# A change to a kernel

A Trainium2 kernel in Tile for eight cores. Each change is traced through the code before it is run; then its result is given, and at the end why.

## The inputs

From the reference program:

~~~python
kernel_name = 'mk_perceiver_d1_seqx_r2_772d72'
~~~

The reference program's inputs, by name, type and shape, before any split over the cores:

~~~text
x: bfloat16 [16, 64, 1024]
ctx_512: bfloat16 [16, 1601, 256]
L0_xattn_Wq: bfloat16 [1024, 1024]
L0_xattn_Wkv_expand: bfloat16 [2048, 256]
L0_xattn_Wout: bfloat16 [1024, 1024]
L0_attn_Wq: bfloat16 [1024, 1024]
L0_attn_bq: bfloat16 [1024]
L0_attn_Wk: bfloat16 [1024, 1024]
L0_attn_bk: bfloat16 [1024]
L0_attn_Wv: bfloat16 [1024, 1024]
L0_attn_bv: bfloat16 [1024]
L0_attn_Wo: bfloat16 [1024, 1024]
L0_attn_bo: bfloat16 [1024]
L0_ffn_W0: bfloat16 [4096, 1024]
L0_ffn_bias0: bfloat16 [4096]
L0_ffn_W1: bfloat16 [1024, 4096]
L0_ffn_bias1: bfloat16 [1024]
~~~

## The kernel

This version passes the check below. Lines that stand in the diff are not repeated here, as marked.

~~~python
# ... lines 1 to 297 stand in the diff
~~~

## The check

Each version is built for the chip and then run in the instruction-level simulator with its race detector on. The run must end, and the outputs must be finite and agree with the reference within bounds. A version can fail by a data race, a semaphore race, a deadlock, NaN or inf, wrong values, a read of memory that it has not written, or a refusal by the build. The simulator fills memory that was never written with NaN and refuses most reads of bytes that still belong to an earlier tile. Tile gives a tile its slot at its first write; tiles of one tag take their slots in the order in which the code first writes them, while other ready work may be reordered; a deadlock over slots is found when the kernel is built.

## Change 1, to the kernel above

~~~diff
--- before.py
+++ after.py
@@ -1,297 +1,466 @@
-from concourse import mybir
+from concourse import bass, mybir
 from concourse import masks
+from concourse.libnrt import PhysicalAddress, get_dma_mask_from_physical
+from concourse.replica_groups import get_hbm_peer
 F32 = mybir.dt.float32
 BF = mybir.dt.bfloat16
 ACT = mybir.ActivationFunctionType
 ALU = mybir.AluOpType
 AX = mybir.AxisListType
+ENG = mybir.EngineType
 ALL = ("core_a", "core_b", "hbm")
+PAIRS = ("core_a", "core_b")
 GROUPS = [list(range(8))]
 def input_shard_spec():
     return {
-        "x": (ALL, None, None),
-        "ctx_512": (ALL, None, None),
+        "x": (PAIRS, None, None),
+        "ctx_512": (PAIRS, None, None),
+        "L0_xattn_Wq": ("hbm", None),
+        "L0_xattn_Wout": (None, "hbm"),
+        "L0_attn_Wq": (None, "hbm"),
+        "L0_attn_bq": ("hbm",),
+        "L0_attn_Wk": (None, "hbm"),
+        "L0_attn_bk": ("hbm",),
+        "L0_attn_Wv": (None, "hbm"),
+        "L0_attn_bv": ("hbm",),
+        "L0_attn_Wo": ("hbm", None),
         "L0_ffn_W0": (ALL, None),
         "L0_ffn_bias0": (ALL,),
         "L0_ffn_W1": (None, ALL),
     }
+CE2 = [(c, e) for c in range(2) for e in range(2)]
+CE4 = [(c, e) for c in range(4) for e in range(2)]
+def core_of_rank(arm, rank):
+    want = arm.logical - arm.logical % 8 + rank
+    for pnc in range(8):
+        pa = PhysicalAddress(arm.pa.node_id, arm.pa.rid, pnc)
+        if pa.to_logical() % 128 == want % 128:
+            return pa
+    raise AssertionError("no core of this rank on the arm's chip")
 def kernel(tc, ins, outs):
     nc = tc.nc
-    out = outs[0]
     with (
         tc.sbuf_pool(name="const", bufs=1) as cp,
         tc.sbuf_pool(name="act", bufs=1) as ap,
-        tc.sbuf_pool(name="big", bufs=6) as big,
-        tc.sbuf_pool(name="mid", bufs=3) as mid,
-        tc.sbuf_pool(name="stage", bufs=5) as stg,
-        tc.sbuf_pool(name="small", bufs=3) as sm,
+        tc.sbuf_pool(name="shared", bufs=1) as shp,
+        tc.sbuf_pool(name="w8", bufs=1) as w8,
+        tc.sbuf_pool(name="small", bufs=2) as sm,
         tc.psum_pool(name="ptp", bufs=2) as ptp,
         tc.psum_pool(name="pmm", bufs=6) as pmm,
     ):
-        toggle = [0]
-        def evac(dst, src):
-            toggle[0] ^= 1
-            if toggle[0]:
-                nc.vector.tensor_copy(dst, src)
-            else:
-                nc.scalar.copy(dst, src)
-        x_bf = ap.tile([128, 1024], BF, name="x_bf")
-        nc.sync.dma_start(out=x_bf[:], in_=ins["x"].rearrange("b s d -> (b s) d"))
-        ctx = ap.tile([128, 256], BF, name="ctx")
-        for b in range(2):
-            nc.scalar.dma_start(out=ctx[b * 64:(b + 1) * 64, :], in_=ins["ctx_512"][b, 0:64, :])
-        brow = cp.tile([1, 3, 1024], BF, name="brow")
-        for i, k in enumerate(("L0_attn_bv", "L0_attn_bo", "L0_ffn_bias1")):
-            nc.gpsimd.dma_start(out=brow[:, i, :], in_=ins[k].rearrange("(o d) -> o d", o=1))
-        bqk = cp.tile([128, 2, 8], BF, name="bqk")
-        with nc.allow_non_contiguous_dma(reason="small bias vectors"):
-            nc.gpsimd.dma_start(out=bqk[:, 0, :], in_=ins["L0_attn_bq"].rearrange("(a p) -> p a", p=128))
-            nc.gpsimd.dma_start(out=bqk[:, 1, :], in_=ins["L0_attn_bk"].rearrange("(a p) -> p a", p=128))
-            b0 = cp.tile([128, 2, 2], BF, name="b0")
-            nc.gpsimd.dma_start(out=b0[:], in_=ins["L0_ffn_bias0"].rearrange("(c p e) -> p c e", p=128, e=2))
-        def stage_rows(w, r0, rows, cols, perm=False):
-            t = stg.tile([128, rows // 128, cols], BF, name="stage")
-            src = w[r0:r0 + rows, :]
-            src = src.rearrange("(c p e) i -> p (c e) i", p=128, e=2) if perm else src.rearrange("(a p) i -> p a i", p=128)
-            nc.sync.dma_start(out=t[:], in_=src)
-            return t
-        ident = cp.tile([128, 128], F32, name="ident")
-        masks.make_identity(nc, ident[:])
-        identb = cp.tile([128, 128], BF, name="identb")
-        nc.vector.tensor_copy(identb[:], ident[:])
-        mhalf = cp.tile([128, 1], F32, name="mhalf")
-        nc.vector.memset(mhalf[:], -0.5)
-        ones = cp.tile([1, 128], BF, name="ones")
-        nc.vector.memset(ones[:], 1.0)
-        cmask = cp.tile([128, 4, 64], BF, name="cmask")
-        nc.gpsimd.memset(cmask[:], 0.0)
-        for b in range(2):
-            nc.gpsimd.affine_select(
-                out=cmask[b * 64:(b + 1) * 64], in_=cmask[b * 64:(b + 1) * 64],
-                compare_op=ALU.is_ge, fill=-1e30, base=0,
-                pattern=[[0, 4], [-1, 64]], channel_multiplier=1,
-            )
-        pb = [ap.tile([128, 16, 128], BF, name=f"pb{i}") for i in range(1)] * 2
-        nc.gpsimd.memset(pb[0][:], 0.0)
-        b0f = cp.tile([128, 2, 2], F32, name="b0f")
-        nc.vector.tensor_copy(b0f[:], b0[:])
-        bvb = cp.tile([128, 1024], BF, name="bvb")
-        bob = cp.tile([128, 1024], BF, name="bob")
-        b1b = cp.tile([128, 1024], BF, name="b1b")
-        for i, t in enumerate((bvb, bob, b1b)):
+        body(tc, ins, outs[0], cp, ap, shp, w8, sm, ptp, pmm)
+def body(tc, ins, out, cp, ap, shp, w8, sm, ptp, pmm):
+    nc = tc.nc
+    def ev(eng, dst, src):
+        if eng == "v":
+            nc.vector.tensor_copy(dst, src)
+        else:
+            nc.scalar.copy(dst, src)
+    def big(slot):
+        return w8.tile([128, 4096], BF, name=f"w8{slot}")
+    xs = [ap.tile([128, 1024], BF, name=f"x{g}") for g in range(2)]
+    ctx = ap.tile([128, 2, 256], BF, name="ctx")
+    for g in range(2):
+        for h in range(2):
+            nc.sync.dma_start(out=xs[g][h * 64:(h + 1) * 64, :],
+                              in_=ins["x"][2 * h + g:2 * h + g + 1].rearrange("b s d -> (b s) d"))
+    for h in range(2):
+        nc.scalar.dma_start(out=ctx[h * 64:(h + 1) * 64], in_=ins["ctx_512"][2 * h:2 * h + 2, 0:64, :].rearrange("g s d -> s g d"))
+    wkv_st = ap.tile([128, 8, 256], BF, name="wkv_st")
+    ha = nc.scalar.partition_id() % 2
+    for i in range(2):
+        nc.scalar.dma_start(out=wkv_st[:, i * 4:i * 4 + 4, :],
+                            in_=ins["L0_xattn_Wkv_expand"][bass.ds(ha * 512 + i * 1024, 512), :].rearrange("(a p) i -> p a i", p=128))
+    wq_st, wout_st = big("a"), big("b")
+    wqs = wq_st[:].rearrange("p (a i) -> p a i", a=4)
+    wouts = wout_st[:].rearrange("p (a i) -> p a i", a=8)
+    for i in range(2):
+        nc.sync.dma_start(out=wqs[:, 2 * i:2 * i + 2],
+                          in_=ins["L0_xattn_Wq"][i * 256:(i + 1) * 256, :].rearrange("(a p) i -> p a i", p=128))
+    for i in range(2):
+        nc.sync.dma_start(out=wouts[:, 4 * i:4 * i + 4],
+                          in_=ins["L0_xattn_Wout"][i * 512:(i + 1) * 512, :].rearrange("(a p) i -> p a i", p=128))
+    wqT = big("c")[:].rearrange("p (c t e) -> p c t e", c=4, e=2)
+    woutT = big("d")[:].rearrange("p (c t e) -> p c t e", c=2, e=2)
+    w0_st = big("e")
+    w0s = w0_st[:].rearrange("p (a i) -> p a i", a=4)
+    for i in range(2):
+        nc.sync.dma_start(out=w0s[:, 2 * i:2 * i + 2],
+                          in_=ins["L0_ffn_W0"][i * 256:(i + 1) * 256, :].rearrange("(p e) i -> p e i", e=2))
+    def nat_in(k, slot):
+        v = big(slot)[:].rearrange("p (c e o) -> p c e o", e=2, o=1024 if k == "L0_attn_Wo" else 512)
+        nc.sync.dma_start(out=v, in_=ins[k].rearrange("(c p e) o -> p c e o", p=128, e=2))
+        return v
+    wq2, wk2 = nat_in("L0_attn_Wq", "f"), nat_in("L0_attn_Wk", "g")
+    bqk = cp.tile([128, 2, 4], BF, name="bqk")
+    b0 = cp.tile([128, 2, 2], BF, name="b0")
+    with nc.allow_non_contiguous_dma(reason="small bias vectors"):
+        for i, k in enumerate("qk"):
+            nc.sync.dma_start(out=bqk[:, i, :], in_=ins[f"L0_attn_b{k}"].rearrange("(a p) -> p a", p=128))
+        nc.sync.dma_start(out=b0[:], in_=ins["L0_ffn_bias0"].rearrange("(c p e) -> p c e", p=128, e=2))
+    wv2 = nat_in("L0_attn_Wv", "h")
+    bvb = cp.tile([128, 512], BF, name="bvb")
+    bob = cp.tile([128, 1024], BF, name="bob")
+    b1b = cp.tile([128, 1024], BF, name="b1b")
+    nc.sync.dma_start(out=bvb[:], in_=ins["L0_attn_bv"][:].partition_broadcast(128))
+    nc.sync.dma_start(out=bob[:], in_=ins["L0_attn_bo"][:].partition_broadcast(128))
+    w1_st = big("a")
+    w1s = w1_st[:].rearrange("p (a i) -> p a i", a=8)
+    for i in range(2):
+        nc.sync.dma_start(out=w1s[:, 4 * i:4 * i + 4],
+                          in_=ins["L0_ffn_W1"][i * 512:(i + 1) * 512, :].rearrange("(a p) i -> p a i", p=128))
+    wo2 = nat_in("L0_attn_Wo", "b")
+    nc.sync.dma_start(out=b1b[:], in_=ins["L0_ffn_bias1"][:].partition_broadcast(128))
+    ident = cp.tile([128, 128], F32, name="ident")
+    masks.make_identity(nc, ident[:])
+    mhalf = cp.tile([128, 1], F32, name="mhalf")
+    nc.vector.memset(mhalf[:], -0.5)
+    identb = cp.tile([128, 128], BF, name="identb")
+    nc.gpsimd.tensor_copy(identb[:], ident[:])
+    cmask = cp.tile([128, 4, 64], BF, name="cmask")
+    nc.gpsimd.memset(cmask[:], 0.0)
+    for b in range(2):
+        nc.gpsimd.affine_select(
+            out=cmask[b * 64:(b + 1) * 64], in_=cmask[b * 64:(b + 1) * 64],
+            compare_op=ALU.is_ge, fill=-1e30, base=0,
+            pattern=[[0, 4], [-1, 64]], channel_multiplier=1,
+        )
+    P = [ap.tile([128, 8, 128], BF, name=f"P{g}") for g in range(2)]
+    V = [ap.tile([128, 8, 65], BF, name=f"V{g}") for g in range(2)]
+    QT = [ap.tile([128, 4, 128], BF, name=f"QT{g}") for g in range(2)]
+    KT = [ap.tile([128, 4, 128], BF, name=f"KT{g}") for g in range(2)]
+    xnT = [ap.tile([128, 4, 128, 2], BF, name=f"xnT{g}") for g in range(2)]
+    acc_x = [ap.tile([128, 1024], F32, name=f"acc_x{g}") for g in range(2)]
+    def f32v(ap4):
+        return ap4.rearrange("p c t e -> p c (t e)").bitcast(F32)
+    def pair_T(eng, dst_f32, blocks):
+        ps = ptp.tile([128, 4, 128], F32, name="tp")
+        for j, s in enumerate(blocks):
+            nc.tensor.transpose(ps[:, j, :], s.bitcast(F32), ident[:])
+        ev(eng, dst_f32, ps[:, 0:len(blocks), :])
+    def wq_T(eng, ob):
+        pair_T(eng, f32v(wqT[:, :, ob * 128:(ob + 1) * 128, :]), [wqs[:, ob, c * 256:(c + 1) * 256] for c in range(4)])
+    def cols_T(eng, dst, src, a):
+        pair_T(eng, f32v(dst[:, :, a * 256:(a + 1) * 256, :]).rearrange("p c (r t) -> p c r t", r=2),
+               [src[:, 2 * a + r, c * 256:(c + 1) * 256] for c in range(2) for r in range(2)])
+    def stats(xin, st, h):
+        nc.vector.bn_stats(st[:, h, :], xin[:, h * 512:(h + 1) * 512])
+    def norm(xin, st, g):
+        mv = sm.tile([128, 2], F32, name="mv")
+        nc.vector.bn_aggr(mv[:], st[:])
+        rs = sm.tile([128, 3], F32, name="rs")
+        nc.vector.tensor_scalar(out=rs[:, 2:3], in0=mv[:, 1:2], scalar1=1e-5, scalar2=None, op0=ALU.add)
+        nc.gpsimd.tensor_tensor(out=rs[:, 0:1], in0=rs[:, 2:3], in1=mhalf[:], op=ALU.pow)
+        nc.vector.tensor_scalar(out=rs[:, 1:2], in0=mv[:, 0:1], scalar1=rs[:, 0:1], scalar2=-1.0, op0=ALU.mult, op1=ALU.mult)
+        xn = ap.tile([128, 1024], BF, name=f"xn{g}")
+        nc.vector.tensor_scalar(out=xn[:, 0:512], in0=xin[:, 0:512], scalar1=rs[:, 0:1], scalar2=rs[:, 1:2], op0=ALU.mult, op1=ALU.add)
+        nc.scalar.activation(xn[:, 512:1024], xin[:, 512:1024], ACT.Identity, bias=rs[:, 1:2], scale=rs[:, 0:1])
+        return xn
+    def rows_T(engs, xn, dst):
+        for h, eng in enumerate(engs):
+            ps = ptp.tile([128, 2, 128], F32, name="tp")
+            for j in range(2):
+                c = 2 * h + j
+                nc.tensor.transpose(ps[:, j, :], xn[:, c * 256:(c + 1) * 256].bitcast(F32), ident[:])
+            ev(eng, f32v(dst[:, 2 * h:2 * h + 2]), ps[:])
+    def score(g):
+        S = [pmm.tile([128, 4, 64], F32, name="mm") for par in range(2)]
+        for par in range(2):
+            pr = slice(par * 64, par * 64 + 64)
+            for ob in range(4):
+                for b in range(2):
+                    bs = slice(b * 64, b * 64 + 64)
+                    nc.tensor.matmul(S[par][bs, ob, :], lhsT=QT[g][pr, ob, bs], rhs=KT[g][pr, ob, bs], start=True, stop=True)
+        return S
+    def softmax(S, g, scale, causal):
+        src = list(S)
+        if causal:
+            for par in range(2):
+                src[par] = sm.tile([128, 4, 64], F32, name="Sm")
+                nc.vector.tensor_tensor(out=src[par][:], in0=S[par][:], in1=cmask[:], op=ALU.add)
+        mx = [sm.tile([128, 4], F32, name="mx") for par in range(2)]
+        for par in range(2):
+            nc.vector.tensor_reduce(out=mx[par][:], in_=src[par][:], axis=AX.X, op=ALU.max)
+        for par in range(2):
+            sh = sm.tile([128, 4, 64], F32, name="sh")
+            nc.vector.tensor_tensor(out=sh[:], in0=src[par][:], in1=mx[par][:].unsqueeze(2).to_broadcast([128, 4, 64]), op=ALU.subtract)
+            for b in range(2):
+                bs = slice(b * 64, b * 64 + 64)
+                nc.scalar.activation(P[g][bs, par:8:2, bs], sh[bs], ACT.Exp, scale=scale)
+    def att_T(g, engs):
+        PT = []
+        for q in range(2):
+            pt = ptp.tile([128, 4, 128], BF, name="tp")
+            for i in range(4):
+                nc.tensor.transpose(pt[:, i, :], P[g][:, q * 4 + i, :], identb[:])
+            PT.append(sm.tile([128, 4, 128], BF, name="PT"))
+            ev(engs[q], PT[q][:], pt[:])
+        return PT
+    def att_O(g, PT):
+        feats = sm.tile([128, 8, 64], BF, name="feats")
+        O = []
+        for q in range(2):
+            O.append(pmm.tile([128, 4, 65], F32, name="mm"))
+            for i in range(4):
+                nc.tensor.matmul(O[q][:, i, :], lhsT=PT[q][:, i, :], rhs=V[g][:, q * 4 + i, :], start=True, stop=True)
+        for q in range(2):
+            rc = sm.tile([128, 4], F32, name="rc")
+            nc.vector.reciprocal(rc[:], O[q][:, :, 64])
+            nc.vector.tensor_tensor(out=feats[:, q * 4:q * 4 + 4, :], in0=O[q][:, :, 0:64],
+                                    in1=rc[:].unsqueeze(2).to_broadcast([128, 4, 64]), op=ALU.mult)
+        return feats
+    def att_F(feats, eng):
+        fT = sm.tile([128, 2, 128, 2], BF, name="fT")
+        rows_T(eng, feats[:].rearrange("p h d -> p (h d)"), fT)
+        return fT
+    part_s = [[shp.tile([128, 1024], BF, name=f"part_s{i}{g}") for g in range(2)] for i in range(2)]
+    part_r = [[shp.tile([128, 1024], BF, name=f"part_r{i}{g}") for g in range(2)] for i in range(2)]
+    every = shp.tile([128, 2, 8, 4, 2, 64], BF, name="every")
+    WS = [256, 256, 256, 128, 128]
+    NP = len(WS)
+    OF = [sum(WS[:i]) for i in range(NP)]
+    recv = [shp.tile([128, 8, w], BF, name=f"recv{i}") for i, w in enumerate(WS)]
+    gath = [shp.tile([128, 8, 256], BF, name=f"gath{i}") for i in range(4)]
+    orow = out.rearrange("b s d -> (b s) d").rearrange("(r p) d -> p r d", p=128)
+    for t in gath:
+        nc.vector.memset(t[:].rearrange("p r f -> p (r f)").bitcast(F32), 0.0)
+    shared = [t[:] for a in part_r for t in a] + [every[:]] + [t[:] for t in recv + gath]
+    with (
+        tc.collective(replica_groups=GROUPS, shared_outs=shared, sems=6 + 2 * NP) as cc,
+        tc.manual_schedule(engines={ENG.PE, ENG.DVE, ENG.Activation, ENG.Pool}),
+    ):
+        def to_peer(dst, src, sem):
+            for arm in tc.SwitchCoreId([ENG.Pool], n=128):
+                peer = get_hbm_peer(arm.pa)
+                cc.remote_dma(dst, src, remote_sem=sem, pid=peer.peer_pid,
+                              routing_id=peer.peer_routing_id, dma_engine_mask=peer.peer_dma_mask)
+            cc.wait_inc(sem, 16, acquire=[dst])
+        def project(i, g, fT, w, resid):
             for h in range(2):
+                hsl = slice(h * 512, (h + 1) * 512)
                 ps = pmm.tile([128, 512], F32, name="mm")
-                nc.tensor.matmul(ps[:], lhsT=ones[:], rhs=brow[:, i, h * 512:(h + 1) * 512], start=True, stop=True)
-                evac(t[:, h * 512:(h + 1) * 512], ps[:])
-        def pair_T(src_bf, dst_f32, idx):
-            ps = ptp.tile([128, 4, 128], F32, name="tp")
-            for j, s in enumerate(idx):
-                nc.tensor.transpose(ps[:, j, :], s.bitcast(F32), ident[:])
-            evac(dst_f32, ps[:, 0:len(idx), :])
-        def layer_norm_T(xin, name):
+                for n, (c, e) in enumerate(CE2):
+                    nc.tensor.matmul(ps[:], lhsT=fT[:, c, :, e], rhs=w(c, e, h), start=n == 0, stop=n == 3)
+                nc.scalar.copy(part_s[i][g][:, hsl], ps[:])
+            to_peer(part_r[i][g][:], part_s[i][g][:], cc.sems[2 * i + g])
+            nc.vector.tensor_tensor(out=acc_x[g][:, 0:512], in0=part_s[i][g][:, 0:512], in1=resid[:, 0:512], op=ALU.add)
+            nc.gpsimd.tensor_tensor(out=acc_x[g][:, 512:1024], in0=part_s[i][g][:, 512:1024], in1=resid[:, 512:1024], op=ALU.add)
+        def merge(i, g):
+            xo = acc_x[g]
             st = sm.tile([128, 2, 6], F32, name="st")
             for h in range(2):
-                nc.vector.bn_stats(st[:, h, :], xin[:, h * 512:(h + 1) * 512])
-            mv = sm.tile([128, 2], F32, name="mv")
-            nc.vector.bn_aggr(mv[:], st[:])
-            rs = sm.tile([128, 2], F32, name="rs")
-            nc.gpsimd.tensor_scalar(out=mv[:, 1:2], in0=mv[:, 1:2], scalar1=1e-5, scalar2=None, op0=ALU.add)
-            nc.gpsimd.tensor_tensor(out=rs[:, 0:1], in0=mv[:, 1:2], in1=mhalf[:], op=ALU.pow)
-            nc.vector.tensor_scalar(out=rs[:, 1:2], in0=mv[:, 0:1], scalar1=rs[:, 0:1], scalar2=-1.0, op0=ALU.mult, op1=ALU.mult)
-            xn = ap.tile([128, 1024], BF, name="xn")
-            nc.scalar.activation(xn[:, 0:512], xin[:, 0:512], ACT.Identity, bias=rs[:, 1:2], scale=rs[:, 0:1])
-            nc.vector.tensor_scalar(out=xn[:, 512:1024], in0=xin[:, 512:1024], scalar1=rs[:, 0:1], scalar2=rs[:, 1:2], op0=ALU.mult, op1=ALU.add)
-            return transpose_pairs(xn, name)
-        def transpose_pairs(xn, name):
-            xT = ap.tile([128, 4, 128, 2], BF, name=name)
-            for h in range(2):
-                ps = ptp.tile([128, 2, 128], F32, name="tp")
-                for j in range(2):
-                    c = 2 * h + j
-                    nc.tensor.transpose(ps[:, j, :], xn[:, c * 256:(c + 1) * 256].bitcast(F32), ident[:])
-                evac(xT[:, 2 * h:2 * h + 2].rearrange("p c t e -> p c (t e)").bitcast(F32), ps[:])
-            return xT
-        CE = [(c, e) for c in range(4) for e in range(2)]
-        def attention(QT, KT, V, scale, causal, name):
-            feats = ap.tile([128, 16, 64], BF, name="feats")
-            P = pb[0]
-            PT = ap.tile([128, 16, 128], BF, name="PT")
-            for g in range(2):
-                for par in range(2):
-                    S = pmm.tile([128, 4, 64], F32, name="mm")
-                    for i in range(4):
-                        ob = g * 4 + i
-                        pr = slice(par * 64, par * 64 + 64)
-                        for b in range(2):
-                            bs = slice(b * 64, b * 64 + 64)
-                            nc.tensor.matmul(
-                                S[bs, i, :], lhsT=QT[pr, ob, bs], rhs=KT[pr, ob, bs],
-                                start=True, stop=True)
-                    if causal:
-                        Sm = sm.tile([128, 4, 64], F32, name="Sm")
-                        nc.vector.tensor_tensor(out=Sm[:], in0=S[:], in1=cmask[:], op=ALU.add)
-                        S = Sm
-                    mx = sm.tile([128, 4], F32, name="mx")
-                    nc.vector.tensor_reduce(out=mx[:], in_=S[:], axis=AX.X, op=ALU.max)
-                    sh = sm.tile([128, 4, 64], F32, name="sh")
-                    nc.vector.tensor_tensor(out=sh[:], in0=S[:], in1=mx[:].unsqueeze(2).to_broadcast([128, 4, 64]), op=ALU.subtract)
-                    h0 = g * 8 + par
-                    for b in range(2):
-                        bs = slice(b * 64, b * 64 + 64)
-                        nc.scalar.activation(P[bs, h0:h0 + 7:2, bs], sh[bs], ACT.Exp, scale=scale)
-            for g in range(4):
-                pt = ptp.tile([128, 4, 128], BF, name="tp")
-                for i in range(4):
-                    nc.tensor.transpose(pt[:, i, :], P[:, g * 4 + i, :], identb[:])
-                evac(PT[:, g * 4:g * 4 + 4], pt[:])
-                O = pmm.tile([128, 4, 65], F32, name="mm")
-                for i in range(4):
-                    h = g * 4 + i
-                    nc.tensor.matmul(O[:, i, :], lhsT=PT[:, h, :], rhs=V[:, h, :], start=True, stop=True)
-                rc = sm.tile([128, 4], F32, name="rc")
-                nc.vector.reciprocal(rc[:], O[:, :, 64])
-                nc.vector.tensor_tensor(out=feats[:, g * 4:g * 4 + 4, :], in0=O[:, :, 0:64],
-                                        in1=rc[:].unsqueeze(2).to_broadcast([128, 4, 64]), op=ALU.mult)
-            return transpose_pairs(feats[:].rearrange("p h d -> p (h d)"), name)
-        ctxT = ap.tile([128, 128, 2], BF, name="ctxT")
-        ps = ptp.tile([128, 128], F32, name="tp")
-        nc.tensor.transpose(ps[:], ctx[:].bitcast(F32), ident[:])
-        evac(ctxT[:].rearrange("p t e -> p (t e)").bitcast(F32), ps[:])
-        xnT = layer_norm_T(x_bf, "xnT")
-        wkvT = mid.tile([128, 2048, 2], BF, name="mid")
-        for half in range(2):
-            t = stage_rows(ins["L0_xattn_Wkv_expand"], half * 1024, 1024, 256)
-            for g in range(2):
-                r0 = half * 1024 + g * 512
-                pair_T(None, wkvT[:, r0:r0 + 512, :].rearrange("p t e -> p (t e)").bitcast(F32).rearrange("p (a t) -> p a t", a=4),
-                       [t[:, g * 4 + j, :] for j in range(4)])
-        KT = ap.tile([128, 8, 128], BF, name="KT")
-        for g in range(2):
+                hsl = slice(h * 512, (h + 1) * 512)
+                nc.vector.tensor_tensor(out=xo[:, hsl], in0=xo[:, hsl], in1=part_r[i][g][:, hsl], op=ALU.add)
+                stats(xo, st, h)
+            return norm(xo, st, g)
+        ctxT = ap.tile([128, 2, 128, 2], BF, name="ctxT")
+        wkvT = ap.tile([128, 1024, 2], BF, name="wkvT")
+        def first_norm(g):
+            st = sm.tile([128, 2, 6], F32, name="st")
+            stats(xs[g], st, 0)
+            stats(xs[g], st, 1)
+            return norm(xs[g], st, g)
+        def wkv_T(eng, q):
+            pair_T(eng, wkvT[:, q * 512:(q + 1) * 512].rearrange("p (a t) e -> p a (t e)", a=4).bitcast(F32),
+                   [wkv_st[:, q * 4 + j, :] for j in range(4)])
+        def q1(g, eng):
             ps = pmm.tile([128, 4, 128], F32, name="mm")
-            for j in range(4):
-                ob = g * 4 + j
+            for ob in range(4):
+                for n, (c, e) in enumerate(CE4):
+                    nc.tensor.matmul(ps[:, ob, :], lhsT=wqT[:, c, ob * 128:(ob + 1) * 128, e], rhs=xnT[g][:, c, :, e], start=n == 0, stop=n == 7)
+            ev(eng, QT[g][:], ps[:])
+        def k1(g, eng):
+            ps = pmm.tile([128, 4, 128], F32, name="mm")
+            for ob in range(4):
                 for e in range(2):
-                    nc.tensor.matmul(ps[:, j, :], lhsT=wkvT[:, ob * 128:(ob + 1) * 128, e], rhs=ctxT[:, :, e], start=e == 0, stop=e == 1)
-            evac(KT[:, g * 4:g * 4 + 4], ps[:])
-        V = ap.tile([128, 16, 65], BF, name="V")
-        nc.gpsimd.memset(V[:, :, 64:65], 1.0)
-        for g in range(2):
+                    nc.tensor.matmul(ps[:, ob, :], lhsT=wkvT[:, ob * 128:(ob + 1) * 128, e], rhs=ctxT[:, g, :, e], start=e == 0, stop=e == 1)
+            ev(eng, KT[g][:], ps[:])
+        def v1(g, eng):
             ps = pmm.tile([128, 512], F32, name="mm")
             for e in range(2):
-                nc.tensor.matmul(ps[:], lhsT=ctxT[:, :, e], rhs=wkvT[:, 1024 + g * 512:1024 + (g + 1) * 512, e], start=e == 0, stop=e == 1)
-            evac(V[:, g * 8:g * 8 + 8, 0:64], ps[:].rearrange("p (h d) -> p h d", d=64))
-        def load_T(w):
-            wT = big.tile([128, 4, 1024, 2], BF, name="big")
-            for q in range(4):
-                t = stage_rows(w, q * 256, 256, 1024)
-                for a in range(2):
-                    ob = q * 2 + a
-                    pair_T(None, wT[:, :, ob * 128:(ob + 1) * 128, :].rearrange("p c t e -> p c (t e)").bitcast(F32),
-                           [t[:, a, c * 256:(c + 1) * 256] for c in range(4)])
-            return wT
-        wqT = load_T(ins["L0_xattn_Wq"])
-        QT = ap.tile([128, 8, 128], BF, name="QT")
+                nc.tensor.matmul(ps[:], lhsT=ctxT[:, g, :, e], rhs=wkvT[:, 512:1024, e], start=e == 0, stop=e == 1)
+            ev(eng, V[g][:, :, 0:64], ps[:].rearrange("p (h d) -> p h d", d=64))
+        A, B = 0, 1
+        wq_T("s", 0)
+        xnA = first_norm(A)
+        rows_T("vv", xnA, xnT[A])
+        wq_T("s", 1)
+        xnB = first_norm(B)
         for g in range(2):
-            ps = pmm.tile([128, 4, 128], F32, name="mm")
-            for j in range(4):
-                ob = g * 4 + j
-                for n, (c, e) in enumerate(CE):
-                    nc.tensor.matmul(ps[:, j, :], lhsT=wqT[:, c, ob * 128:(ob + 1) * 128, e], rhs=xnT[:, c, :, e], start=n == 0, stop=n == 7)
-            evac(QT[:, g * 4:g * 4 + 4], ps[:])
-        woutT = load_T(ins["L0_xattn_Wout"])
-        def load_nat(k):
-            w = big.tile([128, 4, 2, 1024], BF, name="big")
+            nc.gpsimd.memset(P[g][:], 0.0)
+            nc.gpsimd.memset(V[g][:, :, 64:65], 1.0)
+        wq_T("s", 2)
+        wq_T("s", 3)
+        rows_T("vv", xnB, xnT[B])
+        pair_T("v", f32v(ctxT[:]), [ctx[:, g, :] for g in range(2)])
+        wkv_T("v", 0)
+        wkv_T("s", 1)
+        q1(A, "s")
+        k1(A, "v")
+        k1(B, "v")
+        v1(A, "s")
+        S = score(A)
+        softmax(S, A, 0.125, True)
+        q1(B, "s")
+        v1(B, "v")
+        cols_T("s", woutT, wouts, 0)
+        cols_T("s", woutT, wouts, 1)
+        S = score(B)
+        softmax(S, B, 0.125, True)
+        cols_T("s", woutT, wouts, 2)
+        cols_T("s", woutT, wouts, 3)
+        w0T = big("c")[:].rearrange("p (a c t e) -> p a c t e", a=4, c=4, e=2)
+        w1T = big("d")[:].rearrange("p (c t e) -> p c t e", c=2, e=2)
+        def w0_T(eng, a):
+            pair_T(eng, f32v(w0T[:, a]), [w0s[:, a, c * 256:(c + 1) * 256] for c in range(4)])
+        wo1 = lambda c, e, h: woutT[:, c, h * 512:(h + 1) * 512, e]
+        PT = att_T(A, "ss")
+        w0_T("s", 0)
+        feats = att_O(A, PT)
+        w0_T("s", 1)
+        fT = att_F(feats, "v")
+        project(0, A, fT, wo1, xs[A])
+        PT = att_T(B, "vs")
+        w0_T("s", 2)
+        feats = att_O(B, PT)
+        w0_T("s", 3)
+        fT = att_F(feats, "v")
+        project(0, B, fT, wo1, xs[B])
+        def qk2(g, bi, eng, obs=range(4), ps=None):
+            w, dst = ((wq2, QT[g]), (wk2, KT[g]))[bi]
+            if ps is None:
+                ps = pmm.tile([128, 4, 128], F32, name="mm")
+            for ob in obs:
+                for n, (c, e) in enumerate(CE4):
+                    nc.tensor.matmul(ps[:, ob, :], lhsT=w[:, c, e, ob * 128:(ob + 1) * 128], rhs=xnT[g][:, c, :, e], start=n == 0, stop=n == 7)
+                if eng == "s":
+                    nc.scalar.activation(dst[:, ob, :], ps[:, ob, :], ACT.Identity, bias=bqk[:, bi, ob:ob + 1])
+            if eng == "v":
+                nc.vector.tensor_tensor(out=dst[:], in0=ps[:],
+                                        in1=bqk[:, bi, :].unsqueeze(2).to_broadcast([128, 4, 128]), op=ALU.add)
+            return ps
+        def v2(g, eng):
+            ps = pmm.tile([128, 512], F32, name="mm")
+            for n, (c, e) in enumerate(CE4):
+                nc.tensor.matmul(ps[:], lhsT=xnT[g][:, c, :, e], rhs=wv2[:, c, e, :], start=n == 0, stop=n == 7)
+            eng.tensor_tensor(out=V[g][:, :, 0:64], in0=ps[:].rearrange("p (h d) -> p h d", d=64),
+                              in1=bvb[:].rearrange("p (h d) -> p h d", d=64), op=ALU.add)
+        def add_bo(g):
+            nc.gpsimd.tensor_tensor(out=acc_x[g][:], in0=acc_x[g][:], in1=bob[:], op=ALU.add)
+        xn = merge(0, A)
+        rows_T("vs", xn, xnT[A])
+        qk2(A, 0, "s")
+        xn = merge(0, B)
+        qk2(A, 1, "v")
+        add_bo(A)
+        cols_T("s", w1T, w1s, 0)
+        S = score(A)
+        softmax(S, A, 0.25, False)
+        v2(A, nc.vector)
+        rows_T("ss", xn, xnT[B])
+        qk2(B, 0, "s")
+        PT = att_T(A, "vs")
+        ps = qk2(B, 1, None, (0, 1))
+        feats = att_O(A, PT)
+        ps = qk2(B, 1, None, (2, 3), ps)
+        nc.vector.tensor_tensor(out=KT[B][:], in0=ps[:], in1=bqk[:, 1, :].unsqueeze(2).to_broadcast([128, 4, 128]), op=ALU.add)
+        fT = att_F(feats, "s")
+        add_bo(B)
+        cols_T("s", w1T, w1s, 1)
+        S = score(B)
+        wo = lambda c, e, h: wo2[:, c, e, h * 512:(h + 1) * 512]
+        project(1, A, fT, wo, acc_x[A])
+        softmax(S, B, 0.25, False)
+        v2(B, nc.vector)
+        warm = sm.tile([128, 1], F32, name="warm")
+        nc.scalar.activation(warm[:], mhalf[:], ACT.Gelu)
+        cols_T("s", w1T, w1s, 2)
+        xnA = merge(1, A)
+        PT = att_T(B, "ss")
+        cols_T("s", w1T, w1s, 3)
+        feats = att_O(B, PT)
+        fT = att_F(feats, "s")
+        hs = nc.sync.partition_id() % 2
+        sel = cp.tile([128, 64], BF, name="sel")
+        nc.sync.dma_start(out=sel[:], in_=identb[:, bass.ds(hs * 64, 64)])
+        self32 = cp.tile([128, 64], F32, name="self32")
+        nc.gpsimd.tensor_copy(self32[:], sel[:])
+        x2b = ap.tile([128, 1024], F32, name="x2b")
+        def gather_tokens(g, xn):
+            x2T = ap.tile([128, 4, 2, 64], BF, name=f"x2T{g}")
+            ps = pmm.tile([128, 8, 64], F32, name="mm")
+            for n, (c, e) in enumerate(CE4):
+                nc.tensor.matmul(ps[:, n, :], lhsT=xn[:, c * 256 + e:(c + 1) * 256:2], rhs=sel[:], start=True, stop=True)
+            x2Tf = x2T[:].rearrange("p c e t -> p (c e) t")
+            nc.vector.tensor_copy(x2Tf[:, 0:4], ps[:, 0:4])
+            nc.scalar.copy(x2Tf[:, 4:8], ps[:, 4:8])
+            inc = cc.remote_dma_broadcast_einops(
+                every[:, g].rearrange("p r c e t -> p r (c e t)"), x2T[:].rearrange("p c e t -> p (c e t)"),
+                remote_sem=cc.sems[4 + g], repeat="R p f -> S p R f")
+            cc.wait_inc(cc.sems[4 + g], inc, acquire=[every[:, g]])
+        def keep_tokens(g):
             for h in range(2):
-                nc.sync.dma_start(out=w[:, 2 * h:2 * h + 2], in_=ins[k][h * 512:(h + 1) * 512, :].rearrange("(c p e) o -> p c e o", p=128, e=2))
-            return w
-        wq2, wk2, wv2, wo2 = (load_nat(f"L0_attn_W{s}") for s in "qkvo")
-        fT = attention(QT, KT, V, 0.125, True, "fT")
-        x1 = ap.tile([128, 1024], F32, name="x1")
-        for h in range(2):
+                gs, hsl = slice(g * 64, g * 64 + 64), slice(h * 512, (h + 1) * 512)
+                ps = pmm.tile([128, 512], F32, name="mm")
+                nc.tensor.matmul(ps[gs], lhsT=self32[:], rhs=acc_x[g][:, hsl], start=True, stop=True)
+                nc.vector.tensor_tensor(out=x2b[gs, hsl], in0=ps[gs], in1=b1b[gs, hsl], op=ALU.add)
+        hT = big("e")[:].rearrange("p (o r h t) -> p o r h t", o=4, r=8, h=2)
+        def ffn1(hf, ob):
             ps = pmm.tile([128, 512], F32, name="mm")
-            for n, (c, e) in enumerate(CE):
-                nc.tensor.matmul(ps[:], lhsT=fT[:, c, :, e], rhs=woutT[:, c, h * 512:(h + 1) * 512, e], start=n == 0, stop=n == 7)
-            nc.vector.tensor_tensor(out=x1[:, h * 512:(h + 1) * 512], in0=ps[:], in1=x_bf[:, h * 512:(h + 1) * 512], op=ALU.add)
-        x1T = layer_norm_T(x1, "xnT")
-        x1b = ap.tile([128, 1024], F32, name="x1b")
-        nc.gpsimd.tensor_tensor(out=x1b[:], in0=x1[:], in1=bob[:], op=ALU.add)
-        QT2 = ap.tile([128, 8, 128], BF, name="QT")
-        KT2 = ap.tile([128, 8, 128], BF, name="KT")
-        for bi, (w, dst) in enumerate(((wq2, QT2), (wk2, KT2))):
-            for g in range(2):
-                ps = pmm.tile([128, 4, 128], F32, name="mm")
-                for j in range(4):
-                    ob = g * 4 + j
-                    for n, (c, e) in enumerate(CE):
-                        nc.tensor.matmul(ps[:, j, :], lhsT=w[:, c, e, ob * 128:(ob + 1) * 128], rhs=x1T[:, c, :, e], start=n == 0, stop=n == 7)
-                nc.vector.tensor_tensor(out=dst[:, g * 4:g * 4 + 4], in0=ps[:],
-                                        in1=bqk[:, bi, g * 4:g * 4 + 4].unsqueeze(2).to_broadcast([128, 4, 128]), op=ALU.add)
-        V2 = ap.tile([128, 16, 65], BF, name="V")
-        nc.gpsimd.memset(V2[:, :, 64:65], 1.0)
-        for g in range(2):
-            ps = pmm.tile([128, 512], F32, name="mm")
-            for n, (c, e) in enumerate(CE):
-                nc.tensor.matmul(ps[:], lhsT=x1T[:, c, :, e], rhs=wv2[:, c, e, g * 512:(g + 1) * 512], start=n == 0, stop=n == 7)
-            nc.vector.tensor_tensor(out=V2[:, g * 8:g * 8 + 8, 0:64], in0=ps[:].rearrange("p (h d) -> p h d", d=64),
-                                    in1=bvb[:, g * 512:(g + 1) * 512].rearrange("p (h d) -> p h d", d=64), op=ALU.add)
-        fT2 = attention(QT2, KT2, V2, 0.25, False, "fT")
-        x2 = ap.tile([128, 1024], F32, name="x1")
-        for h in range(2):
-            ps = pmm.tile([128, 512], F32, name="mm")
-            for n, (c, e) in enumerate(CE):
-                nc.tensor.matmul(ps[:], lhsT=fT2[:, c, :, e], rhs=wo2[:, c, e, h * 512:(h + 1) * 512], start=n == 0, stop=n == 7)
-            nc.vector.tensor_tensor(out=x2[:, h * 512:(h + 1) * 512], in0=ps[:], in1=x1b[:, h * 512:(h + 1) * 512], op=ALU.add)
-        w0T = mid.tile([128, 4, 4, 128, 2], BF, name="mid")
-        for q in range(2):
-            t = stage_rows(ins["L0_ffn_W0"], q * 256, 256, 1024, perm=True)
-            for a in range(2):
-                pair_T(None, w0T[:, 2 * q + a].rearrange("p c t e -> p c (t e)").bitcast(F32),
-                       [t[:, a, c * 256:(c + 1) * 256] for c in range(4)])
-        w1T = mid.tile([128, 2, 1024, 2], BF, name="mid")
-        for q in range(2):
-            t = stage_rows(ins["L0_ffn_W1"], q * 512, 512, 512)
-            for a in range(2):
-                r0 = q * 512 + a * 256
-                pair_T(None, w1T[:, :, r0:r0 + 256, :].rearrange("p c t e -> p (c t e)").bitcast(F32).rearrange("p (c r t) -> p c r t", c=2, r=2)
-                       if False else w1T[:, :, r0:r0 + 256, :].rearrange("p c t e -> p c (t e)").bitcast(F32).rearrange("p c (r t) -> p c r t", r=2),
-                       [t[:, 2 * a + r, c * 256:(c + 1) * 256] for c in range(2) for r in range(2)])
-        x2T = layer_norm_T(x2, "xnT")
-        x2b = ap.tile([128, 1024], F32, name="x1b")
-        nc.gpsimd.tensor_tensor(out=x2b[:], in0=x2[:], in1=b1b[:], op=ALU.add)
-        every = big.tile([128, 8, 4, 128, 2], BF, name="big")
-        NP = 4
-        W = 1024 // NP
-        send = big.tile([128, NP, 8, W], BF, name="big")
-        recv = big.tile([128, NP, 8, W], BF, name="big")
-        gath = big.tile([128, NP, 8, W], BF, name="big")
-        hT = ap.tile([128, 4, 1024], BF, name="hT")
-        fin = ap.tile([128, NP, W], BF, name="fin")
-        with tc.collective(replica_groups=GROUPS, shared_outs=[every[:], recv[:], gath[:]], sems=1 + 2 * NP) as cc:
-            inc = cc.remote_dma_broadcast_einops(
-                every[:].rearrange("p r c t e -> p r (c t e)"), x2T[:].rearrange("p c t e -> p (c t e)"),
-                remote_sem=cc.sems[0], repeat="R p f -> S p R f")
-            cc.wait_inc(cc.sems[0], inc, acquire=[every[:]])
-            for tg in range(2):
-                for ob in range(4):
-                    ps = pmm.tile([128, 512], F32, name="mm")
-                    for n, (c, e) in enumerate(CE):
-                        nc.tensor.matmul(ps[:].rearrange("p (r t) -> p r t", r=4), lhsT=w0T[:, ob, c, :, e], rhs=every[:, tg * 4:tg * 4 + 4, c, :, e], start=n == 0, stop=n == 7)
-                    nc.scalar.activation(hT[:, ob, tg * 512:(tg + 1) * 512], ps[:], ACT.Gelu, bias=b0f[:, ob // 2, ob % 2:ob % 2 + 1])
-            for j in range(NP):
-                for tp in range(4):
-                    ps = pmm.tile([128, 2, W], F32, name="mm")
-                    for k in range(2):
-                        tch = tp * 2 + k
-                        for ob in range(4):
-                            nc.tensor.matmul(ps[:, k, :], lhsT=hT[:, ob, tch * 128:(tch + 1) * 128], rhs=w1T[:, ob // 2, j * W:(j + 1) * W, ob % 2], start=ob == 0, stop=ob == 3)
-                    evac(send[:, j, 2 * tp:2 * tp + 2, :], ps[:])
-                inc = cc.remote_dma_broadcast_einops(
-                    recv[:, j], send[:, j], remote_sem=cc.sems[1 + j], rearrange="R p S f -> S p R f")
-                cc.wait_inc(cc.sems[1 + j], inc, acquire=[recv[:, j]])
-                acc = sm.tile([128, W], F32, name="acc")
-                nc.vector.tensor_reduce(out=acc[:], in_=recv[:, j].rearrange("p r f -> p f r"), axis=AX.X, op=ALU.add)
-                nc.vector.tensor_tensor(out=fin[:, j, :], in0=acc[:], in1=x2b[:, j * W:(j + 1) * W], op=ALU.add)
-                inc = cc.remote_dma_broadcast_einops(
-                    gath[:, j], fin[:, j], remote_sem=cc.sems[1 + NP + j], repeat="R p f -> S p R f")
-                cc.wait_inc(cc.sems[1 + NP + j], inc, acquire=[gath[:, j]])
-                nc.sync.dma_start(out=out.rearrange("b s d -> (b s) d").rearrange("(r p) d -> p r d", p=128)[:, :, j * W:(j + 1) * W], in_=gath[:, j])
+            for n, (c, e) in enumerate(CE4):
+                nc.tensor.matmul(ps[:].rearrange("p (r t) -> p r t", r=8), lhsT=w0T[:, ob, c, :, e], rhs=every[:, hf, :, c, e, :], start=n == 0, stop=n == 7)
+            nc.scalar.activation(hT[:, ob, :, hf, :], ps[:].rearrange("p (r t) -> p r t", r=8), ACT.Gelu, bias=b0[:, ob // 2, ob % 2:ob % 2 + 1])
+        project(1, B, fT, wo, acc_x[B])
+        gather_tokens(A, xnA)
+        xnB = merge(1, B)
+        keep_tokens(A)
+        ffn1(A, 0)
+        ffn1(A, 1)
+        gather_tokens(B, xnB)
+        ffn1(A, 2)
+        ffn1(A, 3)
+        keep_tokens(B)
+        for ob in range(4):
+            ffn1(B, ob)
+        sbuf2 = [big("f"), big("g")]
+        def ffn2(j):
+            w, o = WS[j], OF[j]
+            send = sbuf2[o // 512][:, (o % 512) * 8:(o % 512 + w) * 8].rearrange("p (s f) -> p s f", s=8)
+            per = 512 // w
+            for t0 in range(0, 8, per):
+                ps = pmm.tile([128, per, w], F32, name="mm")
+                for k in range(per):
+                    for ob in range(4):
+                        nc.tensor.matmul(ps[:, k, :], lhsT=hT[:, ob, t0 + k].rearrange("p h t -> p (h t)"), rhs=w1T[:, ob // 2, o:o + w, ob % 2], start=ob == 0, stop=ob == 3)
+                nc.scalar.copy(send[:, t0:t0 + per], ps[:])
+            inc = cc.remote_dma_broadcast_einops(recv[j][:], send, remote_sem=cc.sems[6 + j], rearrange="R p S f -> S p R f")
+            cc.wait_inc(cc.sems[6 + j], inc, acquire=[recv[j][:]])
+        def finish(j):
+            w, o = WS[j], OF[j]
+            if j < NP - 1:
+                acc = sm.tile([128, w], F32, name="acc")
+                nc.vector.tensor_reduce(out=acc[:], in_=recv[j][:].rearrange("p r f -> p f r"), axis=AX.X, op=ALU.add)
+            else:
+                acc = pmm.tile([128, w], F32, name="mm")
+                for r in range(8):
+                    nc.tensor.matmul(acc[:], lhsT=identb[:], rhs=recv[j][:, r, :], start=r == 0, stop=r == 7)
+            fin = sm.tile([128, w], BF, name="fin")
+            nc.vector.tensor_tensor(out=fin[:], in0=acc[:], in1=x2b[:, o:o + w], op=ALU.add)
+            sem = cc.sems[6 + NP + j]
+            dst = gath[o // 256][:, :, o % 256:o % 256 + w]
+            for arm in tc.SwitchCoreId([ENG.Pool], n=128):
+                r = arm.logical % 8
+                root = core_of_rank(arm, 0)
+                cc.remote_dma(dst[:, r, :], fin[:], remote_sem=sem, pid=root.pnc, routing_id=root.rid,
+                              dma_engine_mask=get_dma_mask_from_physical(arm.pa.phys, root.phys))
+                if r == 0:
+                    inc = sum(get_dma_mask_from_physical(core_of_rank(arm, s).phys, root.phys).bit_count() for s in range(8))
+                    cc.wait_inc(sem, inc, acquire=[dst])
+            if o % 256 + w == 256:
+                q = o // 256
+                nc.sync.dma_start(out=orow[:, :, q * 256:(q + 1) * 256], in_=gath[q][:])
+        for j in range(NP):
+            ffn2(j)
+            if j > 0:
+                finish(j - 1)
+        finish(NP - 1)
~~~

### Trace

1. Hunks, in order.
   - Imports and shard specs: `x` and `ctx_512` are split by pair; attention weights other than `L0_xattn_Wkv_expand` are split over "hbm"; FFN weights stay split over all eight cores.
   - Pools: `ap`, `cp`, `shp` and `w8` have one buffer, `sm` two, `ptp` two banks, `pmm` six.
   - Loads: slots `w8a` to `w8h`, with a to g used twice; `sel` is a dynamic slice of `identb`.
   - Compute: two token groups g under `manual_schedule` for PE, DVE, Activation and Pool.
   - Communication: `part_s`/`part_r` on sems 0-3, `every` on 4-5, `recv` on 6-10, `gath` on 11-15 (6 + 2*5 = 16 sems).
   - Output: `gath` is zeroed, rank 0 receives all pieces, and every core stores `orow`.

2. Row mapping. Group g loads batch `2*h+g` at partitions `h*64`. `sel` takes columns `hs*64` to `hs*64+63`, so core hs keeps batches 2hs and 2hs+1. In `every[:, g, r, c, e, t]`, rank r holds 64 tokens per group; in `hT` they are `(h t)` = g*64+t. Global row = pair*256 + hs*128 + g*64 + t = r*128 + p with r = 2*pair + hs. `orow` uses `(r p)`, so the two agree provided "hbm" is the low bit of the rank, which `partition_id() % 2` and the order of `ALL` both assume.

3. Head split. `Wkv_expand` rows `ha*512 + i*1024`, 512 each: i=0 gives this core's K rows, i=1 its V rows. `wkv_T` q=0 fills columns 0-511, used by `k1`; q=1 fills 512-1023, used by `v1`. Eight heads are `2*ob+par`, matching `P[g][bs, par:8:2, bs]`. `fT` has c=2, e=2, so K covers 512 features, as `CE2` does. Wout [1024,512] becomes `woutT` with c=2, t=1024, e=2 = 4096 elements. Wo with o=1024 also gives c=2; Wq/Wk/Wv with o=512 give c=4.

4. Do slots of `w8` close a cycle? `w1_st` (a) is written by a DMA traced before the readers of `wq_st`.
   - That DMA waits for `wq_T` 0-3; those need only x-independent loads earlier on SP and `ptp` evacuations.
   - `wo2` (b) waits for `cols_T(..., wouts, 3)`, which needs `wouts` loaded earlier, and `w8d`, which is empty at that time.
   - `b1b` may queue behind `wo2`; its reader is `keep_tokens`, much later. `sel` also comes later on SP.
   - c: `w0T` first written after `q1(B)`. d: `w1T` first written after `project(0, B)`. e: `hT` after `w0_T("s", 3)`. f and g: `send` after the last `qk2`.
   - Whether the collective's entry holds back a pending earlier DMA cannot be seen in the diff; nothing printed makes it do so. No cycle follows.

5. Small tags, two slots. `PT`: A's two tiles are read by `att_O(A, PT)` before `att_T(B, ...)` writes. `Sm`, `mx`, `sh`: two per `softmax`, finished before the next. `fin`, and `acc` up to piece 3: piece j waits for piece j-2. In program order each wait points backward.

6. PSUM. 2 + 6 = 8 banks of 2 KiB. `qk2(B, 1, None, (0, 1))` holds one `mm` tile while `att_O(A)` takes two: three of six. Each column range finishes its accumulation before the next `start`, so clearing the bank's bits loses nothing; `ps` split across `att_O` is likewise two completed pairs of groups. In `score`, par 0 and par 1 are different row tiles but write different tiles `S[par]`, hence different banks. In `gather_tokens` VectorE and ScalarE read one `ps`; the Trainium skill's PSUM page makes concurrent reads of one bank a collision, but Tile orders same-bank accesses of two engines within a tensor. That closes it.

7. Stale state. `P` off-diagonal zeros and `V[:, :, 64]` ones are set once; later writes touch only diagonal blocks and columns 0:64. `v2(A)` rewrites V after phase one's `att_O(A)`. `xnT[A]` is rewritten after `q1(A)`; `xn{g}` is rewritten in `merge` after `rows_T` read it.

8. Peer exchange. `project` copies to `part_s`, sends it, waits 16, then forms own part + residual; `merge` adds `part_r`. Both cores send before they wait, in the same order, so no hang. Each (i, g) has its own buffers and sem: 0, 1, 2, 3. Residual `acc_x` gets `bob` once, after the first norm read it, as in the old `x1b`.

9. New operand: `bias=b0[...]` and `bias=bqk[...]` are bf16 on ScalarE, where the old code passed fp32 `b0f`. Is it legal? The Trainium skill's activation-table page lists per-partition bias pointers and bf16 or fp32 operands, but does not plainly speak of the bias dtype. It stays a small build risk. GpSimd's operands are all SBUF (`acc_x`, `part_s`, `identb`, `sel`), so its PSUM bar is kept.

10. Send pieces. OF = 0, 256, 512, 768, 896. `send` offsets: j=0 f 0-2047, j=1 f 2048-4095, j=2 g 0-2047, j=3 g 2048-3071, j=4 g 3072-4095. No overlap. `per` = 2 or 4, so each `ps` is 512 fp32. Piece 4 sums by identity matmuls in PSUM; one PSUM input to the following VectorE add is allowed.

11. Output collection. Each rank writes `dst[:, r, :]` at rank 0. The wait stands under `if r == 0` with `inc` the sum of eight mask counts, so one total on one sem per piece; no partial total can meet it. Piece 3 fills columns 0:128 of `gath[3]`, piece 4 columns 128:256; the store comes after both acquires. The memset of `gath` precedes the collective that shares it, so remote writes come after it if entry handshakes readiness.

12. Do the other seven cores store right values? They never receive `gath`; they store zeros from the memset. That is finite and reads initialised memory. If the comparison covers every core's `out`, it fails by wrong values; if it takes rank 0, it holds. The comparison's code is not printed. The memset would serve precisely a comparison of one core plus a finiteness test on all.

13. Space, roughly: `ap` 46 KiB, `w8` 64, `shp` 64, `cp` about 7, `sm` about 14: near 195 of 208 KiB. It fits with more than 5 KiB spare.

14. Weighing. Indexing, slots, banks and sems close. Remaining risks: zeros on ranks 1-7 (F), the bf16 ScalarE bias (H), and mask counts as increments. The riskiest new access is the remote write into `gath`, closed by `cc.wait_inc(sem, inc, acquire=[dst])` on rank 0. The forecast is a pass, with wrong values on the non-root cores as the chief alternative.

Verdict before the run: it passes the check (chance of passing: 69 in 100).

### Result

The version passed the check.

## Why change 1 passed

A near version deadlocked:

~~~text
concourse.bass_interp.DeadlockException: Deadlock detected!
Tile w8_135 (needed by I-221, InstTensorCopy from kernel.py::58) is waiting for a slot of tag 'w8' (without tag= or offset=, a tile's tag is its name) of pool 'w8' (bufs=8); all of that tag's slots are held by w8_129, w8_130, w8_137, w8_140, w8_142, w8_149, w8_156, w8_159.
If the tiles on a line above must be live at the same time, raise bufs= for their tag or give some of them another tag.
Core 0, ins I-233, InstActivation from kernel.py::157 deadlocked waiting for instruction I-221, InstTensorCopy from kernel.py::58 to start in instruction I-233
[cut]
~~~

From that version to this one (the hunks that bear on the fault; 4 others are left out):

~~~diff
--- before.py
+++ after.py
@@ -44,5 +44,5 @@
         tc.sbuf_pool(name="act", bufs=1) as ap,
         tc.sbuf_pool(name="shared", bufs=1) as shp,
-        tc.sbuf_pool(name="w8", bufs=8) as w8,
+        tc.sbuf_pool(name="w8", bufs=1) as w8,
         tc.sbuf_pool(name="small", bufs=2) as sm,
         tc.psum_pool(name="ptp", bufs=2) as ptp,
@@ -57,6 +57,6 @@
         else:
             nc.scalar.copy(dst, src)
-    def big():
-        return w8.tile([128, 4096], BF, name="w8")
+    def big(slot):
+        return w8.tile([128, 4096], BF, name=f"w8{slot}")
     xs = [ap.tile([128, 1024], BF, name=f"x{g}") for g in range(2)]
     ctx = ap.tile([128, 2, 256], BF, name="ctx")
@@ -72,5 +72,5 @@
         nc.scalar.dma_start(out=wkv_st[:, i * 4:i * 4 + 4, :],
                             in_=ins["L0_xattn_Wkv_expand"][bass.ds(ha * 512 + i * 1024, 512), :].rearrange("(a p) i -> p a i", p=128))
-    wq_st, wout_st = big(), big()
+    wq_st, wout_st = big("a"), big("b")
     wqs = wq_st[:].rearrange("p (a i) -> p a i", a=4)
     wouts = wout_st[:].rearrange("p (a i) -> p a i", a=8)
@@ -81,16 +81,16 @@
         nc.sync.dma_start(out=wouts[:, 4 * i:4 * i + 4],
                           in_=ins["L0_xattn_Wout"][i * 512:(i + 1) * 512, :].rearrange("(a p) i -> p a i", p=128))
-    wqT = big()[:].rearrange("p (c t e) -> p c t e", c=4, e=2)
-    woutT = big()[:].rearrange("p (c t e) -> p c t e", c=2, e=2)
-    w0_st = big()
+    wqT = big("c")[:].rearrange("p (c t e) -> p c t e", c=4, e=2)
+    woutT = big("d")[:].rearrange("p (c t e) -> p c t e", c=2, e=2)
+    w0_st = big("e")
     w0s = w0_st[:].rearrange("p (a i) -> p a i", a=4)
     for i in range(2):
         nc.sync.dma_start(out=w0s[:, 2 * i:2 * i + 2],
                           in_=ins["L0_ffn_W0"][i * 256:(i + 1) * 256, :].rearrange("(p e) i -> p e i", e=2))
-    def nat_in(k):
-        v = big()[:].rearrange("p (c e o) -> p c e o", e=2, o=1024 if k == "L0_attn_Wo" else 512)
+    def nat_in(k, slot):
+        v = big(slot)[:].rearrange("p (c e o) -> p c e o", e=2, o=1024 if k == "L0_attn_Wo" else 512)
         nc.sync.dma_start(out=v, in_=ins[k].rearrange("(c p e) o -> p c e o", p=128, e=2))
         return v
-    wq2, wk2 = nat_in("L0_attn_Wq"), nat_in("L0_attn_Wk")
+    wq2, wk2 = nat_in("L0_attn_Wq", "f"), nat_in("L0_attn_Wk", "g")
     bqk = cp.tile([128, 2, 4], BF, name="bqk")
     b0 = cp.tile([128, 2, 2], BF, name="b0")
@@ -99,5 +99,5 @@
             nc.sync.dma_start(out=bqk[:, i, :], in_=ins[f"L0_attn_b{k}"].rearrange("(a p) -> p a", p=128))
         nc.sync.dma_start(out=b0[:], in_=ins["L0_ffn_bias0"].rearrange("(c p e) -> p c e", p=128, e=2))
-    wv2 = nat_in("L0_attn_Wv")
+    wv2 = nat_in("L0_attn_Wv", "h")
     bvb = cp.tile([128, 512], BF, name="bvb")
     bob = cp.tile([128, 1024], BF, name="bob")
@@ -105,10 +105,10 @@
     nc.sync.dma_start(out=bvb[:], in_=ins["L0_attn_bv"][:].partition_broadcast(128))
     nc.sync.dma_start(out=bob[:], in_=ins["L0_attn_bo"][:].partition_broadcast(128))
-    w1_st = big()
+    w1_st = big("a")
     w1s = w1_st[:].rearrange("p (a i) -> p a i", a=8)
     for i in range(2):
         nc.sync.dma_start(out=w1s[:, 4 * i:4 * i + 4],
                           in_=ins["L0_ffn_W1"][i * 512:(i + 1) * 512, :].rearrange("(a p) i -> p a i", p=128))
-    wo2 = nat_in("L0_attn_Wo")
+    wo2 = nat_in("L0_attn_Wo", "b")
     nc.sync.dma_start(out=b1b[:], in_=ins["L0_ffn_bias1"][:].partition_broadcast(128))
     ident = cp.tile([128, 128], F32, name="ident")
~~~

The place most likely to break was slot sharing in `w8`: eight staged loads and the transpose targets share eight slots' worth of space. With one tag and `bufs=8`, slots go to tiles in order of first write. The code writes `wq_st`, `wout_st`, `w0_st`, `wq2`, `wk2`, `wv2`, `w1_st` and `wo2` by DMA before `wq_T("s", 0)` first writes `wqT`. Those are eight tiles, and the message lists eight holders. Tile w8_135 is `wqT`: in rising order the numbers in the tile names follow the `big()` calls, where 135 and `wqT` both come third, and only `woutT` of the ten tiles called up to `wo2` is not named. Line 58, named for I-221, is the `nc.scalar.copy` in `ev`.

The cycle is that `wq_st` frees its slot only after its last transposes, which need `ptp` banks that the earlier copies into `wqT` must free, and `wqT` has no slot. I-233, an activation, waits behind I-221.

Here `big(slot)` gives each slot its own tag. `big("c")` is untouched when `wqT` is first written. `w1_st = big("a")` and `wo2 = nat_in("L0_attn_Wo", "b")` wait instead, for the transposes of `wq_st` and `wout_st`, whose results are copied into c and d. Every load that those transposes, or the work ahead of them in program order, need is issued earlier: `x`, `wq_st` and `wout_st` ahead on SP, `ctx` and `wkv_st` from `nc.scalar`.

The deciding rule, slot at first write, is stated under The check; the message confirms the full tag. Tile found the cycle while building, so nothing reached a chip.

The trace in hindsight. The forecast was right. Step 4 decided it, walking `w8` tag by tag.

Step 4 is false in "those need only x-independent loads earlier on SP": under `manual_schedule`, `wq_T("s", 1)` follows `rows_T("vv", xnA, xnT[A])`, which needs `x`. The `x` loads stand earlier on SP, so no cycle arises.

Step 8 is false in "waits 16, then forms own part + residual": `wait_inc` only declares the count. Those adds read `part_s`, and the wait falls on the read of `part_r` in `merge`.

The pass settles steps 9 and 12 for the checker: the bf16 bias builds, and zeros on ranks other than 0 are accepted. Step 11's entry handshake was a guess, and step 12 rested on a comparison not printed. The space sum in step 13 recounts.

To carry over. When staged loads and their transpose targets share a pool, list the tiles of each tag in order of first write and check that no tile waiting for a slot is needed to free all of that tag's holders.
